# A change to a kernel

A Trainium2 kernel in raw Bass. Each change is traced through the code before it is run; then its result is given, and at the end why.

## The inputs

From the reference program:

~~~python
kernel_name = 'mk_cond_seq_d1_seqx_r4_31f89e'
~~~

The reference program's inputs, by name, type and shape:

~~~text
x: float32 [8, 512, 256]
cond_2048: float32 [8, 512]
mask_BxSx1_fk1: float32 [8, 512, 1]
L0_cond_ln_w: float32 [256]
L0_cond_ln_b: float32 [256]
L0_cond_Wq: float32 [256, 256]
L0_cond_bq: float32 [256]
L0_cond_Wk: float32 [256, 256]
L0_cond_bk: float32 [256]
L0_cond_Wv: float32 [256, 256]
L0_cond_bv: float32 [256]
L0_cond_W_emb: float32 [512, 512]
L0_cond_b_emb: float32 [512]
L0_cond_ln2_w: float32 [256]
L0_cond_ln2_b: float32 [256]
L0_cond_W_out: float32 [256, 256]
L0_cond_b_out: float32 [256]
~~~

## The kernel

This version passes the check below. Parts that the changes do not touch are left out, as marked.

~~~python
from contextlib import ExitStack
import concourse.bass as bass
from concourse import mybir
ALU = mybir.AluOpType
ACT = mybir.ActivationFunctionType
AX = mybir.AxisListType
F32 = mybir.dt.float32
F32R = mybir.dt.float32r
I32 = mybir.dt.int32
P = 128
HEADS = 8
EPS = 1e-5
MASKED = -1000000.0
LOWEST = -3.0e38
RSQRT_MAGIC = 0x5F3759DF
NEWTON = 3
NEWTON_OPS = 4
def block(nc, x, cond, mask, ln_w, ln_b, Wq, bq, Wk, bk, Wv, bv, W_emb, b_emb, ln2_w, ln2_b, W_out, b_out, out):
    B, S, D = x.shape
    TE = cond.shape[1]
    T = S // P
    C = D // P
    DH = D // HEADS
    HC = P // DH
    KE = TE // P
    ME = 2 * D // P
# ... lines 27 to 30 left out
    with ExitStack() as ctx:
        def sb(name, shape, dt=F32):
            return ctx.enter_context(nc.sbuf_tensor(name, shape, dt))
        def sem(name):
            return ctx.enter_context(nc.semaphore(name))
        bank = [ctx.enter_context(nc.psum_tensor(f"bank{n}", [P, 512], F32)) for n in range(8)]
        K_BANKS = [0, 1]
        QV_BANKS = [2, 3, 4, 5]
        KT_BANKS = [0, 1]
        YT_BANKS = [6, 7]
        QT_BANKS = [2, 3]
        ATT_BANK = 0
        XT_BANKS = [4, 5]
        O_BANKS = [0, 1]
        Y_BANKS = [1, 2, 3, 6]
        LAST_O_BANKS = [2, 3, 4, 5]
        COLS_BANK, COND_T_BANK, BIAS_COL_BANK, BIAS_ROW_BANK = 0, 1, 7, 6
        EMB_BANK = 7
        ident = sb("ident", [P, P])
        head_block = sb("head_block", [P, HC, DH])
        ones = sb("ones", [P, P], F32R)
        wk_raw = sb("wk_raw", [P, C, D])
        wk_hi, wk_lo = sb("wk_hi", [P, C, D], F32R), sb("wk_lo", [P, C, D], F32R)
        wqv_raw = sb("wqv_raw", [P, C, 2 * D])
        wqv_hi, wqv_lo = sb("wqv_hi", [P, C, 2 * D], F32R), sb("wqv_lo", [P, C, 2 * D], F32R)
        wo_raw = sb("wo_raw", [P, C, D])
        wo_hi, wo_lo = sb("wo_hi", [P, C, D], F32R), sb("wo_lo", [P, C, D], F32R)
        vectors = [("ln_w", ln_w, C), ("ln_b", ln_b, C), ("bk", bk, C), ("ln2_w", ln2_w, C), ("ln2_b", ln2_b, C),
                   ("b_emb", b_emb, ME)]
        VR = sum(rows for _, _, rows in vectors)
        vec_rows, vec_cols = sb("vec_rows", [VR, P]), sb("vec_cols", [P, VR])
        col, at = {}, 0
        for name, _, rows in vectors:
            col[name] = vec_cols[:, at:at + rows]
            at += rows
        ln_w_col, ln_b_col, bk_in, ln2_w_col, ln2_b_col, b_emb_col = (
            col[name] for name in ("ln_w", "ln_b", "bk", "ln2_w", "ln2_b", "b_emb"))
        bk_col = sb("bk_col", [P, C])
        bqv_in = sb("bqv_in", [1, 2 * D])
        bqv_row = sb("bqv_row", [1, 2 * D])
        bqv_parts = sb("bqv_parts", [P, 2 * D], F32R)
        bo_all = sb("bo_all", [P, D])
        w_emb = sb("w_emb", [P, KE, 2 * D])
        cond_sb, cond_tanh, cond_silu2 = sb("cond_sb", [B, TE]), sb("cond_tanh", [B, TE]), sb("cond_silu2", [B, TE])
        cond_T = sb("cond_T", [P, KE, B])
        emb_T = sb("emb_T", [P, ME, B])
        half_gain, half_shift = sb("half_gain", [P, C, B]), sb("half_shift", [P, C, B])
        mod_scale, mod_shift = sb("mod_scale", [P, C, B]), sb("mod_shift", [P, C, B])
# ... lines 79 to 81 left out
        stats1, mv1, var1, rstd1, newt1 = (sb("stats1", [P, T, 6]), sb("mv1", [P, T, 2]), sb("var1", [P, T]),
                                           sb("rstd1", [P, T]), sb("newt1", [P, T]))
# ... lines 84 to 100 left out
        h_hi, h_lo = sb("h_hi", [P, C, S], F32R), sb("h_lo", [P, C, S], F32R)
        last_h_hi, last_h_lo = sb("last_h_hi", [P, C, S], F32R), sb("last_h_lo", [P, C, S], F32R)
        x_in, half_x_in, mask_in, stored = sem("x_in"), sem("half_x_in"), sem("mask_in"), sem("stored")
        cond_in, wk_in, wqv_in, wo_in, rows_in, bias_rows_in, emb_in, maskcol_in, bo_in = (
            sem("cond_in"), sem("wk_in"), sem("wqv_in"), sem("wo_in"), sem("rows_in"), sem("bias_rows_in"), sem("emb_in"),
            sem("maskcol_in"), sem("bo_in"))
        ident_zero, ident_ready, consts_ready = sem("ident_zero"), sem("ident_ready"), sem("consts_ready")
        cols_mm, cols_ready = sem("cols_mm"), sem("cols_ready")
        w_hi_ready, w_lo_ready, newton_step = sem("w_hi_ready"), sem("w_lo_ready"), sem("newton_step")
        bias_col_mm, bias_row_mm, bias_step, bias_ready = (
            sem("bias_col_mm"), sem("bias_row_mm"), sem("bias_step"), sem("bias_ready"))
        cond_tanh_ready, cond_silu_ready, cond_T_mm, cond_T_ready, emb_mm, emb_step, mod_ready = (
            sem("cond_tanh_ready"), sem("cond_silu_ready"), sem("cond_T_mm"), sem("cond_T_ready"), sem("emb_mm"),
            sem("emb_step"), sem("mod_ready"))
        xT_mm, k_mm, qv_mm, kT_mm, qT_mm, att_mm, y_mm, yT_mm, o_mm = (
            sem("xT_mm"), sem("k_mm"), sem("qv_mm"), sem("kT_mm"), sem("qT_mm"), sem("att_mm"), sem("y_mm"),
# ... lines 117 to 127 left out
        mask_ready, newton1_step, rstd1_ready, newton2_step, rstd2_ready, yhat_ready, h_lo_ready, x_biased = (
            sem("mask_ready"), sem("newton1_step"), sem("rstd1_ready"), sem("newton2_step"), sem("rstd2_ready"),
            sem("yhat_ready"), sem("h_lo_ready"), sem("x_biased"))
# ... lines 131 to 133 left out
        def await_then(eng, semaphore, value):
            eng.wait_ge(semaphore, value)
            eng.sem_inc(passed, 1)
        @program.sync
        def _(sp):
            def load_x(n):
                sp.dma_start(x_all[:, bass.ds(n, 1)].rearrange("p a t d -> p (a t d)"),
                             x_rows[bass.ds(n, 1)].rearrange("a p n -> (a p) n")).then_inc(x_in, 16)
            def load_mask(n):
                sp.dma_start(mask_raw[:], mask_rows[bass.ds(n, 1)].broadcast_to([P, S])).then_inc(mask_in, 16)
            def store(n):
                sp.wait_ge(out_ready, n * C + C)
                sp.dma_start(out_rows[bass.ds(n, 1)].rearrange("a p n -> (a p) n"),
                             x_all[:, bass.ds(n, 1)].rearrange("p a t d -> p (a t d)")).then_inc(stored, 16)
            half = T // 2
            for b, arrived in enumerate((half_x_in, x_in)):
                sp.dma_start(x_all[:, 0, b * half:(b + 1) * half, :].rearrange("p t d -> p (t d)"),
                             x_rows[0][:, b * half * D:(b + 1) * half * D]).then_inc(arrived, 16)
            row = 0
            for _, vector, rows in vectors:
                sp.dma_start(vec_rows[row:row + rows, :], vector.rearrange("(c p) -> c p", p=P)).then_inc(rows_in, 16)
                row += rows
            sp.dma_start(wk_raw[:], Wk.rearrange("(c p) n -> p c n", p=P)).then_inc(wk_in, 16)
            sp.dma_start(wqv_raw[:, :, 0:D], Wq.rearrange("(c p) n -> p c n", p=P)).then_inc(wqv_in, 16)
            sp.dma_start(wqv_raw[:, :, D:2 * D], Wv.rearrange("(c p) n -> p c n", p=P)).then_inc(wqv_in, 16)
            sp.dma_start(bqv_in[:, 0:D], bq.rearrange("(a d) -> a d", a=1)).then_inc(bias_rows_in, 16)
            sp.dma_start(bqv_in[:, D:2 * D], bv.rearrange("(a d) -> a d", a=1)).then_inc(bias_rows_in, 16)
            load_mask(0)
            sp.dma_start(mask_col[:], mask.rearrange("b (p t) o -> p b (t o)", t=T)).then_inc(maskcol_in, 16)
            sp.dma_start(bo_all[:], b_out.rearrange("(a d) -> a d", a=1).broadcast_to([P, D])).then_inc(bo_in, 16)
            sp.wait_ge(x_in, 16)
            load_x(1)
            sp.dma_start(w_emb[:], W_emb.rearrange("(k p) n -> p k n", p=P)).then_inc(emb_in, 16)
            sp.dma_start(wo_raw[:], W_out.rearrange("(c p) n -> p c n", p=P)).then_inc(wo_in, 16)
            sp.wait_ge(mask_ready, 1)
            load_mask(1)
            with sp.Fori(2, B) as n:
                sp.wait_ge(x_in, n * 16)
                load_x(n)
            sp.wait_ge(mask_ready, 2)
            load_mask(2)
            with sp.Fori(3, B) as n:
                sp.wait_ge(mask_ready, n)
                load_mask(n)
                store(n - 3)
            for n in range(B - 3, B - 1):
                store(n)
            for b in range(2):
                sp.wait_ge(out_ready, C * (B - 1) + b + 1)
                tiles = slice(b * T // 2, (b + 1) * T // 2)
                sp.dma_start(out_rows[B - 1][:, tiles.start * D:tiles.stop * D],
                             x_all[:, B - 1, tiles].rearrange("p t d -> p (t d)")).then_inc(stored, 16)
            sp.wait_ge(stored, 16 * (B + 1))
        @program.tensor
        def _(pe):
            def split_product(out_ap, stationary, moving, last=None, before=None):
                for c in range(C):
                    if before is not None:
                        before(c)
                    s_hi, s_lo = stationary(c)
                    m_hi, m_lo = moving(c)
                    nc.tensor.matmul(out_ap, lhsT=s_hi, rhs=m_hi, start=c == 0, stop=False)
                    nc.tensor.matmul(out_ap, lhsT=s_hi, rhs=m_lo, start=False, stop=False)
                    ins = nc.tensor.matmul(out_ap, lhsT=s_lo, rhs=m_hi, start=False, stop=c == C - 1 and last is None)
                if last is not None:
                    if before is not None:
                        before(C)
                    ins = nc.tensor.matmul(out_ap, lhsT=last[0], rhs=last[1], start=False, stop=True)
                return ins
            def tokens(t):
                return slice(t * P, (t + 1) * P)
            def channels(c):
                return slice(c * P, (c + 1) * P)
            def first_transpose_x():
                for t in range(T):
                    pe.wait_ge(xhat_ready, t + 1)
                    for c in range(C):
                        ins = nc.tensor.transpose(bank[XT_BANKS[c]][:, tokens(t)], xhat[:, t, channels(c)], ident[:])
                        if t == T - 1:
                            ins.then_inc(xT_mm, 1)
            def transpose_x(n):
                pe.wait_ge(xhat_ready, n * T + T)
                for c in range(C):
                    for t in range(T):
                        ins = nc.tensor.transpose(bank[XT_BANKS[c]][:, tokens(t)], xhat[:, t, channels(c)], ident[:])
                    ins.then_inc(xT_mm, 1)
            def project_k(n):
                pe.wait_ge(xT_lo_ready, n * C + C)
                for m in range(C):
                    if m == 1:
                        pe.wait_ge(y_ready, n * T - T + 1)
                    split_product(bank[K_BANKS[m]][:, :],
                                  lambda c: (wk_hi[:, c, channels(m)], wk_lo[:, c, channels(m)]),
                                  lambda c: (xT_hi[:, c, :], xT_lo[:, c, :])).then_inc(k_mm, 1)
            def first_project_k_hi():
                for m in range(C):
                    for c in range(C):
                        if m == 0:
                            pe.wait_ge(xT_hi_ready, c + 1)
                        for w in (wk_hi, wk_lo):
                            nc.tensor.matmul(bank[K_BANKS[m]][:, :], lhsT=w[:, c, channels(m)], rhs=xT_hi[:, c, :],
                                             start=c == 0 and w is wk_hi, stop=False)
            def first_project_k_lo():
                pe.wait_ge(xT_lo_ready, C)
                for m in range(C):
                    for c in range(C):
                        ins = nc.tensor.matmul(bank[K_BANKS[m]][:, :], lhsT=wk_hi[:, c, channels(m)],
                                               rhs=xT_lo[:, c, :], start=False, stop=c == C - 1)
                    ins.then_inc(k_mm, 1)
            def project_qv(n, t, first):
                def await_bias(c):
                    if c == C:
                        pe.wait_ge(bias_ready, 1)
                if not first and t < 2:
                    pe.wait_ge(y_ready, n * T - T + t + 2)
                split_product(bank[QV_BANKS[t]][:, :],
                              lambda c: (xT_hi[:, c, tokens(t)], xT_lo[:, c, tokens(t)]),
                              lambda c: (wqv_hi[:, c, :], wqv_lo[:, c, :]),
                              last=(ones[:], bqv_parts[:]), before=await_bias if first and t == 0 else None).then_inc(qv_mm, 1)
            def transpose_k(n, out):
                if out:
                    pe.wait_ge(out_ready, n * C - C)
                pe.wait_ge(k_exp_ready, n * C + C)
                for t in range(T):
# ... lines 258 to 260 left out
                    if t % 2 == 1:
                        ins.then_inc(kT_mm, 1)
            def transpose_y(n, first=False):
                if first:
                    pe.wait_ge(emb_step, 1)
                pe.wait_ge(yhat_ready, n * T + T)
                for c in range(C):
# ... lines 268 to 277 left out
            def attend_k_v(n):
# ... lines 279 to 285 left out
                ins.then_inc(att_mm, 1)
            def attend_q(n, first):
                pe.wait_ge(qT_ready, n * C + C)
                for t in range(T):
# ... lines 290 to 297 left out
            def project_out_half(b):
                for t in (2 * b, 2 * b + 1):
                    ins = split_product(bank[O_BANKS[b]][:, (t % 2) * D:(t % 2 + 1) * D],
                                        lambda c: (h_hi[:, c, tokens(t)], h_lo[:, c, tokens(t)]),
                                        lambda c: (wo_hi[:, c, :], wo_lo[:, c, :]))
                ins.then_inc(o_mm, 1)
            def project_out(n):
                pe.wait_ge(h_lo_ready, n * C + C)
                pe.wait_ge(k_masked, n * C + 3 * C)
                for b in range(2):
                    project_out_half(b)
# ... lines 309 to 329 left out
            def bias_columns():
                pe.wait_ge(wk_in, 16)
                for m in range(C):
                    for c in range(C):
                        ins = nc.tensor.matmul(bank[BIAS_COL_BANK][:, m:m + 1], lhsT=wk_raw[:, c, channels(m)],
                                               rhs=ln_b_col[:, c:c + 1], start=c == 0, stop=c == C - 1)
                ins.then_inc(bias_col_mm, 1)
            def bias_row():
                pe.wait_ge(wqv_in, 32)
                for c in range(C):
                    ins = nc.tensor.matmul(bank[BIAS_ROW_BANK][0:1, :], lhsT=ln_b_col[:, c:c + 1],
                                           rhs=wqv_raw[:, c, :], start=c == 0, stop=c == C - 1)
                ins.then_inc(bias_row_mm, 1)
            def transpose_cond():
                pe.wait_ge(cond_silu_ready, 1)
                for k in range(KE):
                    ins = nc.tensor.transpose(bank[COND_T_BANK][:, k * B:(k + 1) * B], cond_silu2[:, k * P:(k + 1) * P],
                                              ident[0:B, 0:B])
                ins.then_inc(cond_T_mm, 1)
            def embed(m):
                pe.wait_ge(emb_in, 16)
                for k in range(KE):
                    ins = nc.tensor.matmul(bank[EMB_BANK][:, m * B:(m + 1) * B], lhsT=w_emb[:, k, m * P:(m + 1) * P],
                                           rhs=cond_T[:, k, :], start=k == 0, stop=k == KE - 1)
                ins.then_inc(emb_mm, 1)
            def step(i, number=2, last=False):
                first, second = number == 0, number == 1
                for t in range(T):
                    if t == 2 and number >= 2:
                        project_out(i - 2)
                    project_qv(i, t, first)
                    if second:
                        embed(t)
                transpose_k(i, number >= 2)
                if not first:
                    transpose_y(i - 1, second)
                transpose_q(i)
                attend_k_v(i)
                if not last:
                    transpose_x(i + 1)
                attend_q(i, first)
                if not last:
                    project_k(i + 1)
            pe.wait_ge(ident_ready, 1)
            pe.wait_ge(rows_in, 16 * len(vectors))
            nc.tensor.transpose(bank[COLS_BANK][:, 0:VR], vec_rows[:], ident[0:VR, 0:VR]).then_inc(cols_mm, 1)
            pe.wait_ge(cols_ready, 1)
            transpose_cond()
            first_transpose_x()
            pe.wait_ge(w_lo_ready, 1)
            pe.wait_ge(cond_T_ready, 1)
            first_project_k_hi()
            bias_row()
            bias_columns()
            first_project_k_lo()
            pe.wait_ge(w_lo_ready, 2)
            step(0, number=0)
            step(1, number=1)
# ... lines 388 to 396 left out
        def _(dve):
            def average(n, stats, mv, step_sem):
                await_then(dve, step_sem, n * 4 + 1)
                for t in range(T):
                    ins = nc.vector.bn_aggr(mv[:, t, :], stats[:, t, :])
                ins.then_inc(step_sem, 1)
            def add_eps(n, mv, var, step_sem):
                dve.wait_ge(step_sem, n * 4 + 2)
                nc.vector.tensor_scalar(var[:], mv[:, :, 1], EPS, None, ALU.add).then_inc(step_sem, 1)
            def halve_bits(n, var, bits, step_sem):
                dve.wait_ge(step_sem, n * 4 + 3)
                nc.vector.tensor_scalar(bits[:], var[:].bitcast(I32), 1, None, ALU.logical_shift_right).then_inc(step_sem, 1)
            def guess(n, bits, rstd, step_sem, seed_sem):
                dve.wait_ge(step_sem, n * 4 + 4)
                nc.vector.tensor_scalar(rstd[:].bitcast(I32), bits[:], -1.0, float(RSQRT_MAGIC), ALU.mult,
                                        ALU.add).then_inc(seed_sem, 1)
            def newton_stages(count, var, rstd, work, ready):
                def square():
                    nc.vector.tensor_tensor(work[:], rstd[:], rstd[:], ALU.mult).then_inc(newton_step, 1)
                def half_product():
                    nc.vector.scalar_tensor_tensor(out=work[:], in0=work[:], scalar=-0.5, in1=var[:], op0=ALU.mult,
                                                   op1=ALU.mult).then_inc(newton_step, 1)
                def correct():
                    return nc.vector.scalar_tensor_tensor(out=rstd[:], in0=work[:], scalar=1.5, in1=rstd[:], op0=ALU.add,
                                                          op1=ALU.mult)
                def stage(s, at):
                    if at or s:
                        dve.wait_ge(newton_step, count + 3 * s + at)
                    (square, half_product)[at]()
                def corrected(s):
                    dve.wait_ge(newton_step, count + 3 * s + 2)
                    correct().then_inc(newton_step if s < NEWTON - 1 else ready, 1)
                return [stage_of for s in range(NEWTON) for stage_of in
                        (lambda s=s: stage(s, 0), lambda s=s: stage(s, 1), lambda s=s: corrected(s))]
            def x_statistics(n, halves=False):
                if halves:
                    dve.wait_ge(half_x_in, 16)
                else:
                    dve.wait_ge(x_in, n * 16 + 16)
                for t in range(T):
                    if halves and t == T // 2:
                        dve.wait_ge(x_in, 16)
                    ins = nc.vector.bn_stats(stats1[:, t, :], x_all[:, bass.ds(n, 1), t, :].rearrange("p a d -> p (a d)"))
                ins.then_inc(ln1_step, 1)
            def x_stages(n):
                return [lambda: average(n, stats1, mv1, ln1_step), lambda: add_eps(n, mv1, var1, ln1_step),
                        lambda: halve_bits(n, var1, bits1, ln1_step), lambda: guess(n, bits1, rstd1, ln1_step, seed1)]
            def y_stages(n):
                return [lambda: average(n, stats2, mv2, ln2_step), lambda: add_eps(n, mv2, var2, ln2_step),
                        lambda: halve_bits(n, var2, bits2, ln2_step), lambda: guess(n, bits2, rstd2, ln2_step, seed2)]
            def normalise_x(n):
                dve.wait_ge(rstd1_ready, n + 1)
                for t in range(T):
                    nc.vector.tensor_scalar(xhat[:, t, :], x_all[:, bass.ds(n, 1), t, :].rearrange("p a d -> p (a d)"),
                                            mv1[:, t, 0:1], rstd1[:, t:t + 1], ALU.subtract, ALU.mult).then_inc(xhat_ready, 1)
            def rest_of_xT(n):
                for c in range(C):
                    dve.wait_ge(xT_hi_ready, n * C + c + 1)
                    nc.vector.tensor_tensor(xT_lo[:, c, :], bank[XT_BANKS[c]][:, :], xT_hi[:, c, :].bitcast(F32),
                                            ALU.subtract).then_inc(xT_lo_ready, 1)
            def mask_k(n, c):
                dve.wait_ge(mask_ready, n + 1)
                await_then(dve, k_mm, n * C + c + 1)
                nc.vector.tensor_tensor_reduce(k_exp[:, c, :], bank[K_BANKS[c]][:, :],
                                               mask_add[:].rearrange("p t s -> p (t s)"), 1.0, LOWEST,
                                               ALU.add, ALU.max, k_max[:, c:c + 1]).then_inc(k_masked, 1)
            def shift_k(n):
                dve.wait_ge(k_masked, n * C + C)
                nc.vector.tensor_tensor(k_shift[:], k_max[:], bk_col[:], ALU.add).then_inc(k_step, 1)
            def bias_k(n):
                dve.wait_ge(k_step, n + 1)
                nc.vector.tensor_tensor(k_bias[:], bk_col[:], k_shift[:], ALU.subtract).then_inc(k_bias_ready, 1)
            def shift_q(n, t):
                q = bank[QV_BANKS[t]][:, 0:D].rearrange("p (h d) -> p h d", h=HEADS)
                dve.wait_ge(qv_mm, n * T + t + 1)
                nc.vector.tensor_reduce(q_max[:, t, :], q, AX.X, ALU.max).then_inc(q_max_ready, 1)
                dve.wait_ge(q_max_ready, n * T + t + 1)
                nc.vector.tensor_tensor(q_exp[:, t, :].rearrange("p (h d) -> p h d", h=HEADS), q,
                                        q_max[:, t, :].unsqueeze(2).to_broadcast([P, HEADS, DH]),
                                        ALU.subtract).then_inc(q_shifted, 1)
            def copy_k(n):
                dve.wait_ge(kT_mm, n * 2 + 1)
                nc.vector.tensor_copy(k_sb[:, 0:2, :].rearrange("p t d -> p (t d)"), bank[KT_BANKS[0]][:, :]).then_inc(k_low_ready, 1)
            def invert_k_sum(n):
                dve.wait_ge(k_exp_ready, n * C + C)
                nc.vector.reciprocal(k_rsum[:], k_sum[:]).then_inc(rsum_ready, 1)
# ... lines 483 to 489 left out
            def y_parts(t):
                return bank[Y_BANKS[t]][:, 0:C * (P + HC)].rearrange("p (c n) -> p c n", c=C)
            def invert_q_sums(n, t):
                dve.wait_ge(y_mm, n * T + t + 1)
                nc.vector.reciprocal(q_rsum[:, t, :].rearrange("p (c h) -> p c h", c=C),
                                     y_parts(t)[:, :, P:P + HC]).then_inc(y_rsum_ready, 1)
# ... lines 496 to 501 left out
            def y_statistics(n, t):
                dve.wait_ge(y_ready, n * T + t + 1)
                ins = nc.vector.bn_stats(stats2[:, t, :], y_sb[:, t, :])
                if t == T - 1:
                    ins.then_inc(ln2_step, 1)
# ... lines 507 to 521 left out
            def last_yhat(n):
                dve.wait_ge(rstd2_ready, n + 1)
                for t in range(T):
                    nc.vector.tensor_scalar(y_sb[:, t, :], y_sb[:, t, :], mv2[:, t, 0:1], rstd2[:, t:t + 1],
                                            ALU.subtract, ALU.mult).then_inc(yhat_ready, 1)
            def last_z(n, c):
                dve.wait_ge(yT_mm, n * C + c + 1)
                nc.vector.tensor_scalar(h_full[:, c, :], bank[YT_BANKS[c]][:, :], mod_scale[:, c, n:n + 1],
                                        mod_shift[:, c, n:n + 1], ALU.mult, ALU.add).then_inc(z_ready, 1)
            def last_rest_of_h(n, c):
                dve.wait_ge(h_hi_ready, n * C + c + 1)
                nc.vector.tensor_tensor(last_h_lo[:, c, :], h_full[:, c, :], last_h_hi[:, c, :].bitcast(F32),
                                        ALU.subtract).then_inc(last_h_lo_ready, 1)
            def last_add_out(n, t):
                dve.wait_ge(o_mm, n * 2 + t + 1)
                ins = nc.vector.tensor_tensor(x_all[:, n, t, :], bank[LAST_O_BANKS[t]][:, 0:D], x_all[:, n, t, :], ALU.add)
                if t % 2:
                    ins.then_inc(out_ready, 1)
            def copy_qT(n):
                for c in range(C):
                    dve.wait_ge(qT_mm, n * C + c + 1)
                    nc.vector.tensor_copy(qT[:, c, :], bank[QT_BANKS[c]][:, :]).then_inc(qT_ready, 1)
            def gate_h(n, c):
                dve.wait_ge(tanh_ready, n * C + c + 1)
                nc.vector.scalar_tensor_tensor(out=h_full[:, c, :], in0=h_tanh[:, c, :], scalar=1.0, in1=h_full[:, c, :],
                                               op0=ALU.add, op1=ALU.mult).then_inc(h_ready, 1)
            def add_out(n, b):
                dve.wait_ge(x_biased, n + 1)
                dve.wait_ge(o_mm, n * 2 + b + 1)
                rows = x_all[:, bass.ds(n, 1), 2 * b:2 * b + 2, :].rearrange("p a t d -> p (a t d)")
                nc.vector.tensor_tensor(rows, bank[O_BANKS[b]][:, :], rows, ALU.add).then_inc(out_ready, 1)
            def rest_of_scaled(lo, raw, hi, order):
                dve.wait_ge(w_hi_ready, order)
                for c in range(C):
                    ins = nc.vector.scalar_tensor_tensor(out=lo[:, c, :], in0=raw[:, c, :], scalar=ln_w_col[:, c:c + 1],
                                                         in1=hi[:, c, :].bitcast(F32), op0=ALU.mult, op1=ALU.subtract)
                ins.then_inc(w_lo_ready, 1)
            def rest_of_wo():
                dve.wait_ge(w_hi_ready, 3)
                nc.vector.tensor_tensor(wo_lo[:], wo_raw[:], wo_hi[:].bitcast(F32), ALU.subtract).then_inc(w_lo_ready, 1)
            def copy_cols():
                dve.wait_ge(cols_mm, 1)
                nc.vector.tensor_copy(vec_cols[:], bank[COLS_BANK][:, 0:VR]).then_inc(cols_ready, 1)
            def key_bias():
                dve.wait_ge(bias_col_mm, 1)
                nc.vector.tensor_tensor(bk_col[:], bank[BIAS_COL_BANK][:, 0:C], bk_in[:], ALU.add).then_inc(bias_ready, 1)
            def query_value_bias():
                dve.wait_ge(bias_row_mm, 1)
                dve.wait_ge(bias_rows_in, 32)
                dve.wait_ge(consts_ready, 1)
                nc.vector.tensor_tensor(bqv_row[:], bank[BIAS_ROW_BANK][0:1, :], bqv_in[:], ALU.add).then_inc(bias_step, 1)
                dve.wait_ge(bias_step, 1)
                nc.vector.tensor_copy(bqv_parts[0:1, :], bqv_row[:]).then_inc(bias_step, 1)
                dve.wait_ge(bias_step, 2)
                nc.vector.tensor_tensor(bqv_parts[32:33, :], bqv_row[:], bqv_parts[0:1, :].bitcast(F32),
                                        ALU.subtract).then_inc(bias_ready, 1)
            def silu_cond():
                dve.wait_ge(cond_tanh_ready, 1)
                nc.vector.scalar_tensor_tensor(out=cond_silu2[:], in0=cond_tanh[:], scalar=1.0, in1=cond_sb[:],
                                               op0=ALU.add, op1=ALU.mult).then_inc(cond_silu_ready, 1)
            def copy_cond_T():
                dve.wait_ge(cond_T_mm, 1)
                nc.vector.tensor_copy(cond_T[:].rearrange("p k b -> p (k b)"), bank[COND_T_BANK][:, 0:KE * B]).then_inc(cond_T_ready, 1)
            def modulation():
                dve.wait_ge(emb_mm, ME)
                for m in range(ME):
                    ins = nc.vector.tensor_scalar(emb_T[:, m, :], bank[EMB_BANK][:, m * B:(m + 1) * B], 0.5, b_emb_col[:, m:m + 1],
                                                  ALU.mult, ALU.add)
                ins.then_inc(emb_step, 1)
                dve.wait_ge(emb_step, 1)
                nc.vector.tensor_scalar(half_gain[:], emb_T[:, 0:C, :], 1.0, 0.5, ALU.add, ALU.mult)
                nc.vector.tensor_scalar(half_shift[:], emb_T[:, C:2 * C, :], 0.5, None, ALU.mult).then_inc(emb_step, 1)
                dve.wait_ge(emb_step, 2)
                for c in range(C):
                    nc.vector.tensor_scalar(mod_scale[:, c, :], half_gain[:, c, :], ln2_w_col[:, c:c + 1], None, ALU.mult)
                    ins = nc.vector.scalar_tensor_tensor(out=mod_shift[:, c, :], in0=half_gain[:, c, :], scalar=ln2_b_col[:, c:c + 1],
                                                         in1=half_shift[:, c, :], op0=ALU.mult, op1=ALU.add)
                ins.then_inc(mod_ready, 1)
            def step(i, number=2, stats=True):
                first, second = number == 0, number == 1
                x_stage, y_stage = x_stages(i + 2), y_stages(i)
                shift_q(i, 0)
                shift_q(i, 1)
                normalise_x(i + 1)
                if number >= 2:
                    add_out(i - 2, 0)
                    add_out(i - 2, 1)
                shift_q(i, 2)
                shift_q(i, 3)
                if second:
                    modulation()
                copy_k(i)
                invert_k_sum(i)
                if stats:
                    x_statistics(i + 2)
                    x_stage[0]()
                if not first:
                    gate_h(i - 1, 0)
                if stats:
                    x_stage[1]()
                normalise_att(i)
                if stats:
                    x_stage[2]()
                rest_of_xT(i + 1)
                if stats:
                    x_stage[3]()
                normalise_y(i)
                if not first:
                    gate_h(i - 1, 1)
                for t in range(T):
                    y_statistics(i, t)
                mask_k(i + 1, 0)
                y_stage[0]()
                mask_k(i + 1, 1)
                y_stage[1]()
                shift_k(i + 1)
                y_stage[2]()
                bias_k(i + 1)
                y_stage[3]()
# ... lines 641 to 671 left out
            x_statistics(0, halves=True)
            for stage in x_stages(0):
                stage()
            silu_cond()
            dve.wait_ge(seed1, 1)
            newton_x = newton_stages(0, var1, rstd1, newt1, rstd1_ready)
            for stage in newton_x[:3]:
                stage()
            copy_cols()
            for stage in newton_x[3:]:
                stage()
            copy_cond_T()
            normalise_x(0)
            rest_of_scaled(wk_lo, wk_raw, wk_hi, 1)
            rest_of_xT(0)
            rest_of_scaled(wqv_lo, wqv_raw, wqv_hi, 2)
            x_statistics(1)
            for stage in x_stages(1):
                stage()
            query_value_bias()
            key_bias()
            for c in range(C):
                mask_k(0, c)
            shift_k(0)
# ... lines 696 to 704 left out
        def _(act):
            def split_hi_x(n):
                for c in range(C):
                    act.wait_ge(xT_mm, n * C + c + 1)
                    nc.scalar.activation(xT_hi[:, c, :], bank[XT_BANKS[c]][:, :], ACT.Copy).then_inc(xT_hi_ready, 1)
            def exp_k(n):
                act.wait_ge(k_bias_ready, n + 1)
                for c in range(C):
                    nc.scalar.activation(k_exp[:, c, :], k_exp[:, c, :], ACT.Exp, bias=k_bias[:, c:c + 1],
                                         accum_out=k_sum[:, c:c + 1]).then_inc(k_exp_ready, 1)
            def exp_q_and_mask_v(n, t):
                act.wait_ge(q_shifted, n * T + t + 1)
                nc.scalar.activation(q_exp[:, t, :], q_exp[:, t, :], ACT.Exp).then_inc(q_exp_ready, 1)
                nc.scalar.activation(v_sb[:, t, :], bank[QV_BANKS[t]][:, D:2 * D], ACT.Copy,
                                     scale=mask_col[:, bass.ds(n, 1), t:t + 1].rearrange("p a t -> p (a t)")).then_inc(v_ready, 1)
            def normalise_y(n):
                act.wait_ge(y_bias_ready, n + 1)
                for t in range(T):
                    nc.scalar.activation(y_sb[:, t, :], y_sb[:, t, :], ACT.Identity, scale=rstd2[:, t:t + 1],
                                         bias=y_bias[:, t:t + 1]).then_inc(yhat_ready, 1)
            def copy_k(n):
                act.wait_ge(kT_mm, n * 2 + 2)
                nc.scalar.activation(k_sb[:, 2:4, :].rearrange("p t d -> p (t d)"), bank[KT_BANKS[1]][:, :],
                                     ACT.Copy).then_inc(k_high_ready, 1)
            def copy_qT(n):
                for c in range(C):
                    act.wait_ge(qT_mm, n * C + c + 1)
                    nc.scalar.activation(qT[:, c, :], bank[QT_BANKS[c]][:, :], ACT.Copy).then_inc(qT_ready, 1)
            def modulate(n, c):
# ... lines 734 to 738 left out
            def split_hi_h(n, h_hi=h_hi):
                for c in range(C):
                    act.wait_ge(h_ready, n * C + c + 1)
                    nc.scalar.activation(h_hi[:, c, :], h_full[:, c, :], ACT.Copy).then_inc(h_hi_ready, 1)
            def step(i, first=False, second=False):
                exp_q_and_mask_v(i, 0)
                exp_q_and_mask_v(i, 1)
                if not first:
                    normalise_y(i - 1)
                exp_q_and_mask_v(i, 2)
                exp_q_and_mask_v(i, 3)
                copy_k(i)
                if second:
                    act.wait_ge(mod_ready, 1)
                if not first:
                    modulate(i - 1, 0)
                copy_qT(i)
                split_hi_x(i + 1)
                if not first:
                    modulate(i - 1, 1)
                    split_hi_h(i - 1)
                exp_k(i + 1)
            def last_step(i):
# ... lines 762 to 770 left out
                for c in range(C):
                    act.wait_ge(yT_mm, i * C + c + 1)
                    if c == 1:
                        act.wait_ge(z_ready, 1)
                    nc.scalar.activation(h_tanh[:, c, :], bank[YT_BANKS[c]][:, :], ACT.Tanh, scale=mod_scale[:, c, i:i + 1],
                                         bias=mod_shift[:, c, i:i + 1]).then_inc(tanh_ready, 1)
                split_hi_h(i, last_h_hi)
            act.dma_start(cond_sb[:], cond).then_inc(cond_in, 16)
            act.wait_ge(cond_in, 16)
            nc.scalar.activation(cond_tanh[:], cond_sb[:], ACT.Tanh, scale=0.5).then_inc(cond_tanh_ready, 1)
            act.wait_ge(cols_ready, 1)
            for arrived, raw, hi in ((16, wk_raw, wk_hi), (32, wqv_raw, wqv_hi)):
                act.wait_ge(wk_in if raw is wk_raw else wqv_in, arrived)
                for c in range(C):
                    ins = nc.scalar.activation(hi[:, c, :], raw[:, c, :], ACT.Copy, scale=ln_w_col[:, c:c + 1])
                ins.then_inc(w_hi_ready, 1)
            split_hi_x(0)
            act.wait_ge(wo_in, 16)
            nc.scalar.activation(wo_hi[:], wo_raw[:], ACT.Copy).then_inc(w_hi_ready, 1)
            act.wait_ge(maskcol_in, 16)
            exp_k(0)
            step(0, first=True)
# ... lines 793 to 797 left out
        def _(pool):
# ... lines 799 to 804 left out
            def newton(n, var, rstd, work, seed_sem, step_sem, ready_sem):
# ... lines 806 to 808 left out
                for s in range(NEWTON):
                    at = s * NEWTON_OPS
                    if s:
                        pool.wait_ge(step_sem, done * steps + at)
                    nc.gpsimd.tensor_tensor(work[:], rstd[:], rstd[:], ALU.mult).then_inc(step_sem, 1)
                    pool.wait_ge(step_sem, done * steps + at + 1)
                    nc.gpsimd.tensor_tensor(work[:], work[:], var[:], ALU.mult).then_inc(step_sem, 1)
                    await_then(pool, step_sem, done * steps + at + 2)
                    nc.gpsimd.tensor_scalar(work[:], work[:], -0.5, 1.5, ALU.mult, ALU.add).then_inc(step_sem, 1)
                    pool.wait_ge(step_sem, done * steps + at + 3)
                    ins = nc.gpsimd.tensor_tensor(rstd[:], rstd[:], work[:], ALU.mult)
                    ins.then_inc(step_sem if s < NEWTON - 1 else ready_sem, 1)
            def newton_x(n):
                newton(n, var1, rstd1, newt1, seed1, newton1_step, rstd1_ready)
            def newton_y(n):
# ... lines 824 to 828 left out
            def bias_x(n):
                pool.wait_ge(xhat_ready, n * T + T)
                rows = x_all[:, bass.ds(n, 1), :, :].rearrange("p a t d -> p (a t) d")
                nc.gpsimd.tensor_tensor(rows, rows, bo_all[:].unsqueeze(1).to_broadcast([P, T, D]), ALU.add).then_inc(x_biased, 1)
            def rest_of_h(n, h_hi=h_hi, h_lo=h_lo, chunks=C):
                for c in range(chunks):
                    pool.wait_ge(h_hi_ready, n * C + c + 1)
                    nc.gpsimd.tensor_tensor(h_lo[:, c, :], h_full[:, c, :], h_hi[:, c, :].bitcast(F32),
                                            ALU.subtract).then_inc(h_lo_ready, 1)
            def step(i, first=False, stats=True):
                prepare_mask(i + 1)
                bias_x(i + 1)
                if stats:
                    newton_x(i + 2)
                if not first:
                    rest_of_h(i - 1)
                newton_y(i)
# ... lines 846 to 869 left out
_INS = ["x", "cond_2048", "mask_BxSx1_fk1", "L0_cond_ln_w", "L0_cond_ln_b", "L0_cond_Wq", "L0_cond_bq", "L0_cond_Wk",
        "L0_cond_bk", "L0_cond_Wv", "L0_cond_bv", "L0_cond_W_emb", "L0_cond_b_emb", "L0_cond_ln2_w", "L0_cond_ln2_b",
        "L0_cond_W_out", "L0_cond_b_out"]
def kernel(**inputs):
# ... lines 874 to 878 left out
    for name in _INS:
        a = np.ascontiguousarray(inputs[name])
        arrays[f"in_{name}"] = a
        args.append(nc.dram_tensor(f"in_{name}", a.shape, mybir.dt.from_np(a.dtype), kind="ExternalInput").ap())
    shape = np.asarray(inputs["x"]).shape
    out = nc.dram_tensor("out", shape, F32, kind="ExternalOutput").ap()
# ... lines 885 to 888 left out
~~~

## The check

Each version is built for the chip and then run in the instruction-level simulator with its race detector on. The run must end, and the outputs must be finite and agree with the reference within bounds. A version can fail by a data race, a semaphore race, a deadlock, NaN or inf, wrong values, a read of memory that it has not written, or a refusal by the build. The simulator fills memory that was never written with NaN and refuses most reads of bytes that still belong to an earlier tile. The race detector takes semaphore waits and drains, with what follows from them, as order. Queue order serves between TensorE's matmuls and transposes, except in the row-tile case below; on another engine it does not order a compute instruction's write after an earlier compute instruction's read, whatever the distance. It also counts as data races, when nothing orders them, two engines on one PSUM bank and 32-partition quadrant, reads included; two matmuls from different row tiles of one tiling mode into one bank and quadrant; and two Pool instructions in which different Q7 cores both read or both write the same 16 partitions, the cores being counted from each operand's start partition. A wait on an engine's compute instruction covers its earlier compute instructions. Most reads of SBUF or PSUM bytes last written under another tensor's name are refused, padding included.

## Change 1, to the kernel above

~~~diff
--- before.py
+++ after.py
@@ -44,7 +44,7 @@
         O_BANKS = [0, 1]
         Y_BANKS = [1, 2, 3, 6]
         LAST_O_BANKS = [2, 3, 4, 5]
-        COLS_BANK, COND_T_BANK, BIAS_COL_BANK, BIAS_ROW_BANK = 0, 1, 7, 6
+        COLS_BANK, LATE_COLS_BANK, BIAS_COL_BANK, BIAS_ROW_BANK = 0, 3, 7, 6
         EMB_BANK = 7
         ident = sb("ident", [P, P])
         head_block = sb("head_block", [P, HC, DH])
@@ -55,16 +55,19 @@
         wqv_hi, wqv_lo = sb("wqv_hi", [P, C, 2 * D], F32R), sb("wqv_lo", [P, C, 2 * D], F32R)
         wo_raw = sb("wo_raw", [P, C, D])
         wo_hi, wo_lo = sb("wo_hi", [P, C, D], F32R), sb("wo_lo", [P, C, D], F32R)
-        vectors = [("ln_w", ln_w, C), ("ln_b", ln_b, C), ("bk", bk, C), ("ln2_w", ln2_w, C), ("ln2_b", ln2_b, C),
-                   ("b_emb", b_emb, ME)]
-        VR = sum(rows for _, _, rows in vectors)
-        vec_rows, vec_cols = sb("vec_rows", [VR, P]), sb("vec_cols", [P, VR])
-        col, at = {}, 0
-        for name, _, rows in vectors:
-            col[name] = vec_cols[:, at:at + rows]
-            at += rows
+        early_vectors = [("ln_w", ln_w, C), ("ln_b", ln_b, C), ("bk", bk, C)]
+        late_vectors = [("ln2_w", ln2_w, C), ("ln2_b", ln2_b, C), ("b_emb", b_emb, ME)]
+        EARLY, LATE = (sum(rows for _, _, rows in v) for v in (early_vectors, late_vectors))
+        early_rows, early_cols = sb("early_rows", [EARLY, P]), sb("early_cols", [P, EARLY])
+        late_rows, late_cols = sb("late_rows", [LATE, P]), sb("late_cols", [P, KE * B + LATE])
+        col = {}
+        for vectors, cols, at in ((early_vectors, early_cols, 0), (late_vectors, late_cols, KE * B)):
+            for name, _, rows in vectors:
+                col[name] = cols[:, at:at + rows]
+                at += rows
         ln_w_col, ln_b_col, bk_in, ln2_w_col, ln2_b_col, b_emb_col = (
             col[name] for name in ("ln_w", "ln_b", "bk", "ln2_w", "ln2_b", "b_emb"))
+        cond_T = late_cols[:, 0:KE * B].rearrange("p (k b) -> p k b", k=KE)
         bk_col = sb("bk_col", [P, C])
         bqv_in = sb("bqv_in", [1, 2 * D])
         bqv_row = sb("bqv_row", [1, 2 * D])
@@ -72,7 +75,6 @@
         bo_all = sb("bo_all", [P, D])
         w_emb = sb("w_emb", [P, KE, 2 * D])
         cond_sb, cond_tanh, cond_silu2 = sb("cond_sb", [B, TE]), sb("cond_tanh", [B, TE]), sb("cond_silu2", [B, TE])
-        cond_T = sb("cond_T", [P, KE, B])
         emb_T = sb("emb_T", [P, ME, B])
         half_gain, half_shift = sb("half_gain", [P, C, B]), sb("half_shift", [P, C, B])
         mod_scale, mod_shift = sb("mod_scale", [P, C, B]), sb("mod_shift", [P, C, B])
@@ -101,16 +103,16 @@
         h_hi, h_lo = sb("h_hi", [P, C, S], F32R), sb("h_lo", [P, C, S], F32R)
         last_h_hi, last_h_lo = sb("last_h_hi", [P, C, S], F32R), sb("last_h_lo", [P, C, S], F32R)
         x_in, half_x_in, mask_in, stored = sem("x_in"), sem("half_x_in"), sem("mask_in"), sem("stored")
-        cond_in, wk_in, wqv_in, wo_in, rows_in, bias_rows_in, emb_in, maskcol_in, bo_in = (
-            sem("cond_in"), sem("wk_in"), sem("wqv_in"), sem("wo_in"), sem("rows_in"), sem("bias_rows_in"), sem("emb_in"),
+        cond_in, wk_in, wq_in, wv_in, wo_in, early_in, late_in, bias_rows_in, emb_in, maskcol_in, bo_in = (
+            sem("cond_in"), sem("wk_in"), sem("wq_in"), sem("wv_in"), sem("wo_in"), sem("early_in"), sem("late_in"), sem("bias_rows_in"), sem("emb_in"),
             sem("maskcol_in"), sem("bo_in"))
         ident_zero, ident_ready, consts_ready = sem("ident_zero"), sem("ident_ready"), sem("consts_ready")
         cols_mm, cols_ready = sem("cols_mm"), sem("cols_ready")
         w_hi_ready, w_lo_ready, newton_step = sem("w_hi_ready"), sem("w_lo_ready"), sem("newton_step")
         bias_col_mm, bias_row_mm, bias_step, bias_ready = (
             sem("bias_col_mm"), sem("bias_row_mm"), sem("bias_step"), sem("bias_ready"))
-        cond_tanh_ready, cond_silu_ready, cond_T_mm, cond_T_ready, emb_mm, emb_step, mod_ready = (
-            sem("cond_tanh_ready"), sem("cond_silu_ready"), sem("cond_T_mm"), sem("cond_T_ready"), sem("emb_mm"),
+        cond_tanh_ready, cond_silu_ready, late_cols_mm, late_cols_ready, emb_mm, emb_step, mod_ready = (
+            sem("cond_tanh_ready"), sem("cond_silu_ready"), sem("late_cols_mm"), sem("late_cols_ready"), sem("emb_mm"),
             sem("emb_step"), sem("mod_ready"))
         xT_mm, k_mm, qv_mm, kT_mm, qT_mm, att_mm, y_mm, yT_mm, o_mm = (
             sem("xT_mm"), sem("k_mm"), sem("qv_mm"), sem("kT_mm"), sem("qT_mm"), sem("att_mm"), sem("y_mm"),
@@ -145,19 +147,23 @@
                 sp.wait_ge(out_ready, n * C + C)
                 sp.dma_start(out_rows[bass.ds(n, 1)].rearrange("a p n -> (a p) n"),
                              x_all[:, bass.ds(n, 1)].rearrange("p a t d -> p (a t d)")).then_inc(stored, 16)
+            def load_vectors(vectors, row_tile, arrived):
+                row = 0
+                for _, vector, rows in vectors:
+                    sp.dma_start(row_tile[row:row + rows, :], vector.rearrange("(c p) -> c p", p=P)).then_inc(arrived, 16)
+                    row += rows
             half = T // 2
             for b, arrived in enumerate((half_x_in, x_in)):
                 sp.dma_start(x_all[:, 0, b * half:(b + 1) * half, :].rearrange("p t d -> p (t d)"),
                              x_rows[0][:, b * half * D:(b + 1) * half * D]).then_inc(arrived, 16)
-            row = 0
-            for _, vector, rows in vectors:
-                sp.dma_start(vec_rows[row:row + rows, :], vector.rearrange("(c p) -> c p", p=P)).then_inc(rows_in, 16)
-                row += rows
+            load_vectors(early_vectors, early_rows, early_in)
             sp.dma_start(wk_raw[:], Wk.rearrange("(c p) n -> p c n", p=P)).then_inc(wk_in, 16)
-            sp.dma_start(wqv_raw[:, :, 0:D], Wq.rearrange("(c p) n -> p c n", p=P)).then_inc(wqv_in, 16)
-            sp.dma_start(wqv_raw[:, :, D:2 * D], Wv.rearrange("(c p) n -> p c n", p=P)).then_inc(wqv_in, 16)
+            sp.dma_start(wqv_raw[:, :, 0:D], Wq.rearrange("(c p) n -> p c n", p=P)).then_inc(wq_in, 16)
+            sp.dma_start(wqv_raw[:, :, D:2 * D], Wv.rearrange("(c p) n -> p c n", p=P)).then_inc(wv_in, 16)
             sp.dma_start(bqv_in[:, 0:D], bq.rearrange("(a d) -> a d", a=1)).then_inc(bias_rows_in, 16)
             sp.dma_start(bqv_in[:, D:2 * D], bv.rearrange("(a d) -> a d", a=1)).then_inc(bias_rows_in, 16)
+            sp.dma_start(cond_sb[:], cond).then_inc(cond_in, 16)
+            load_vectors(late_vectors, late_rows, late_in)
             load_mask(0)
             sp.dma_start(mask_col[:], mask.rearrange("b (p t) o -> p b (t o)", t=T)).then_inc(maskcol_in, 16)
             sp.dma_start(bo_all[:], b_out.rearrange("(a d) -> a d", a=1).broadcast_to([P, D])).then_inc(bo_in, 16)
@@ -244,6 +250,8 @@
                 def await_bias(c):
                     if c == C:
                         pe.wait_ge(bias_ready, 1)
+                if first and t == 1:
+                    pe.wait_ge(late_cols_ready, 1)
                 if not first and t < 2:
                     pe.wait_ge(y_ready, n * T - T + t + 2)
                 split_product(bank[QV_BANKS[t]][:, :],
@@ -335,17 +343,20 @@
                                                rhs=ln_b_col[:, c:c + 1], start=c == 0, stop=c == C - 1)
                 ins.then_inc(bias_col_mm, 1)
             def bias_row():
-                pe.wait_ge(wqv_in, 32)
-                for c in range(C):
-                    ins = nc.tensor.matmul(bank[BIAS_ROW_BANK][0:1, :], lhsT=ln_b_col[:, c:c + 1],
-                                           rhs=wqv_raw[:, c, :], start=c == 0, stop=c == C - 1)
+                for b, arrived in enumerate((wq_in, wv_in)):
+                    pe.wait_ge(arrived, 16)
+                    half = slice(b * D, (b + 1) * D)
+                    for c in range(C):
+                        ins = nc.tensor.matmul(bank[BIAS_ROW_BANK][0:1, half], lhsT=ln_b_col[:, c:c + 1],
+                                               rhs=wqv_raw[:, c, half], start=c == 0, stop=c == C - 1)
                 ins.then_inc(bias_row_mm, 1)
-            def transpose_cond():
+            def transpose_late():
                 pe.wait_ge(cond_silu_ready, 1)
+                pe.wait_ge(late_in, 16 * len(late_vectors))
                 for k in range(KE):
-                    ins = nc.tensor.transpose(bank[COND_T_BANK][:, k * B:(k + 1) * B], cond_silu2[:, k * P:(k + 1) * P],
-                                              ident[0:B, 0:B])
-                ins.then_inc(cond_T_mm, 1)
+                    nc.tensor.transpose(bank[LATE_COLS_BANK][:, k * B:(k + 1) * B], cond_silu2[:, k * P:(k + 1) * P], ident[0:B, 0:B])
+                nc.tensor.transpose(bank[LATE_COLS_BANK][:, KE * B:KE * B + LATE], late_rows[:],
+                                    ident[0:LATE, 0:LATE]).then_inc(late_cols_mm, 1)
             def embed(m):
                 pe.wait_ge(emb_in, 16)
                 for k in range(KE):
@@ -371,16 +382,15 @@
                 if not last:
                     project_k(i + 1)
             pe.wait_ge(ident_ready, 1)
-            pe.wait_ge(rows_in, 16 * len(vectors))
-            nc.tensor.transpose(bank[COLS_BANK][:, 0:VR], vec_rows[:], ident[0:VR, 0:VR]).then_inc(cols_mm, 1)
+            pe.wait_ge(early_in, 16 * len(early_vectors))
+            nc.tensor.transpose(bank[COLS_BANK][:, 0:EARLY], early_rows[:], ident[0:EARLY, 0:EARLY]).then_inc(cols_mm, 1)
             pe.wait_ge(cols_ready, 1)
-            transpose_cond()
+            bias_row()
             first_transpose_x()
             pe.wait_ge(w_lo_ready, 1)
-            pe.wait_ge(cond_T_ready, 1)
             first_project_k_hi()
-            bias_row()
             bias_columns()
+            transpose_late()
             first_project_k_lo()
             pe.wait_ge(w_lo_ready, 2)
             step(0, number=0)
@@ -561,7 +571,7 @@
                 nc.vector.tensor_tensor(wo_lo[:], wo_raw[:], wo_hi[:].bitcast(F32), ALU.subtract).then_inc(w_lo_ready, 1)
             def copy_cols():
                 dve.wait_ge(cols_mm, 1)
-                nc.vector.tensor_copy(vec_cols[:], bank[COLS_BANK][:, 0:VR]).then_inc(cols_ready, 1)
+                nc.vector.tensor_copy(early_cols[:], bank[COLS_BANK][:, 0:EARLY]).then_inc(cols_ready, 1)
             def key_bias():
                 dve.wait_ge(bias_col_mm, 1)
                 nc.vector.tensor_tensor(bk_col[:], bank[BIAS_COL_BANK][:, 0:C], bk_in[:], ALU.add).then_inc(bias_ready, 1)
@@ -579,9 +589,9 @@
                 dve.wait_ge(cond_tanh_ready, 1)
                 nc.vector.scalar_tensor_tensor(out=cond_silu2[:], in0=cond_tanh[:], scalar=1.0, in1=cond_sb[:],
                                                op0=ALU.add, op1=ALU.mult).then_inc(cond_silu_ready, 1)
-            def copy_cond_T():
-                dve.wait_ge(cond_T_mm, 1)
-                nc.vector.tensor_copy(cond_T[:].rearrange("p k b -> p (k b)"), bank[COND_T_BANK][:, 0:KE * B]).then_inc(cond_T_ready, 1)
+            def copy_late_cols():
+                dve.wait_ge(late_cols_mm, 1)
+                nc.vector.tensor_copy(late_cols[:], bank[LATE_COLS_BANK][:, 0:KE * B + LATE]).then_inc(late_cols_ready, 1)
             def modulation():
                 dve.wait_ge(emb_mm, ME)
                 for m in range(ME):
@@ -602,7 +612,8 @@
                 x_stage, y_stage = x_stages(i + 2), y_stages(i)
                 shift_q(i, 0)
                 shift_q(i, 1)
-                normalise_x(i + 1)
+                if not first:
+                    normalise_x(i + 1)
                 if number >= 2:
                     add_out(i - 2, 0)
                     add_out(i - 2, 1)
@@ -611,6 +622,8 @@
                 if second:
                     modulation()
                 copy_k(i)
+                if first:
+                    normalise_x(i + 1)
                 invert_k_sum(i)
                 if stats:
                     x_statistics(i + 2)
@@ -672,24 +685,21 @@
             x_statistics(0, halves=True)
             for stage in x_stages(0):
                 stage()
-            silu_cond()
+            copy_cols()
             dve.wait_ge(seed1, 1)
-            newton_x = newton_stages(0, var1, rstd1, newt1, rstd1_ready)
-            for stage in newton_x[:3]:
+            for stage in newton_stages(0, var1, rstd1, newt1, rstd1_ready):
                 stage()
-            copy_cols()
-            for stage in newton_x[3:]:
-                stage()
-            copy_cond_T()
             normalise_x(0)
             rest_of_scaled(wk_lo, wk_raw, wk_hi, 1)
+            query_value_bias()
+            silu_cond()
             rest_of_xT(0)
             rest_of_scaled(wqv_lo, wqv_raw, wqv_hi, 2)
+            copy_late_cols()
+            key_bias()
             x_statistics(1)
             for stage in x_stages(1):
                 stage()
-            query_value_bias()
-            key_bias()
             for c in range(C):
                 mask_k(0, c)
             shift_k(0)
@@ -775,15 +785,15 @@
                     nc.scalar.activation(h_tanh[:, c, :], bank[YT_BANKS[c]][:, :], ACT.Tanh, scale=mod_scale[:, c, i:i + 1],
                                          bias=mod_shift[:, c, i:i + 1]).then_inc(tanh_ready, 1)
                 split_hi_h(i, last_h_hi)
-            act.dma_start(cond_sb[:], cond).then_inc(cond_in, 16)
+            act.wait_ge(cols_ready, 1)
+            for arrived, raw, hi in (((wk_in,), wk_raw, wk_hi), ((wq_in, wv_in), wqv_raw, wqv_hi)):
+                for weights_in in arrived:
+                    act.wait_ge(weights_in, 16)
+                for c in range(C):
+                    ins = nc.scalar.activation(hi[:, c, :], raw[:, c, :], ACT.Copy, scale=ln_w_col[:, c:c + 1])
+                ins.then_inc(w_hi_ready, 1)
             act.wait_ge(cond_in, 16)
             nc.scalar.activation(cond_tanh[:], cond_sb[:], ACT.Tanh, scale=0.5).then_inc(cond_tanh_ready, 1)
-            act.wait_ge(cols_ready, 1)
-            for arrived, raw, hi in ((16, wk_raw, wk_hi), (32, wqv_raw, wqv_hi)):
-                act.wait_ge(wk_in if raw is wk_raw else wqv_in, arrived)
-                for c in range(C):
-                    ins = nc.scalar.activation(hi[:, c, :], raw[:, c, :], ACT.Copy, scale=ln_w_col[:, c:c + 1])
-                ins.then_inc(w_hi_ready, 1)
             split_hi_x(0)
             act.wait_ge(wo_in, 16)
             nc.scalar.activation(wo_hi[:], wo_raw[:], ACT.Copy).then_inc(w_hi_ready, 1)
~~~

### Trace

1. The diff, in order.
 - Bank names: `COND_T_BANK` (1) goes; `LATE_COLS_BANK` is 3.
 - `vec_rows`/`vec_cols` split into `early_rows`/`early_cols` (ln_w, ln_b, bk) and `late_rows`/`late_cols` (ln2_w, ln2_b, b_emb). `cond_T` becomes a view of `late_cols`.
 - Semaphores: `wqv_in` becomes `wq_in` and `wv_in`; `rows_in` becomes `early_in` and `late_in`; `cond_T_mm`/`cond_T_ready` become `late_cols_mm`/`late_cols_ready`.
 - SP: vector loads split; the `cond_sb` load moves here from ACT.
 - PE: `project_qv` gains a wait at first, t == 1; `bias_row` works in halves and moves up; `transpose_late` replaces `transpose_cond`; one wait is removed.
 - DVE: prologue reordered; in step 0 `normalise_x(1)` moves after `copy_k(0)`.
 - ACT: the cond tanh moves after the weight splits.

2. Shapes. Two `YT_BANKS` indexed by c give C = 2, so D = 256; four `QV_BANKS` give T = 4; ME = 4. EARLY = 2+2+2 = 6 and LATE = 2+2+4 = 8. The `at` loop starts at 0 and at KE*B, so the late names lie at columns KE*B to KE*B+8. Does KE*B+8 fit 512 fp32 columns of bank 3? If TE is 2048, as the name `cond_2048` suggests, KE = 16 and only a B of 32 or more would fail. At B = 32, `x_all` would take 128 KiB per partition, `w_emb` 32, three [B, TE] tensors 24 and the weights 24. That is 208 KiB before anything else, and the Trainium skill gives about 208 KiB usable. The passing kernel therefore has a smaller B, and the bank holds the tile.

3. SP loads. `early_in` receives three increments of 16 and PE waits for `16 * len(early_vectors)` = 48, the full count. `late_in` is also 48, waited in `transpose_late`. `wq_in` and `wv_in` get 16 each; both PE and ACT wait for both before reading their halves. `cond_in` gets 16 from SP and ACT waits 16. DVE's `silu_cond` reads `cond_sb` without its own `cond_in` wait, but it waits `cond_tanh_ready`, which ACT raises after `cond_in`. Ordered.

4. First transpose: `early_rows[:]` with `ident[0:6, 0:6]` into bank 0 columns 0:6. DVE's `copy_cols` writes `early_cols` and raises `cols_ready`. PE waits for that before anything reuses bank 0. ACT reads `ln_w_col` after `cols_ready`; DVE's `rest_of_scaled` reads it after `w_hi_ready`, which follows. `key_bias` reads `bk_in` after `bias_col_mm`, which PE raises after `cols_ready`. All have writers and waits.

5. `bias_row`, now before `first_transpose_x`. It writes bank 6, row 0, columns 0:256 then 256:512. The second half's `start` clears the written bits of the whole bank and quadrant; does this spoil the first half? Bits are cleared, not data, and the first half's group is already finished, so its sum stays. The increment sits on the last matmul. DVE reads bank 6 after `bias_row_mm`. The next printed writer of bank 6 is `Y_BANKS[3]` territory in step 0, and PE waits `bias_ready` 1 in the first `project_qv`. That increment comes from `query_value_bias`, whose read of bank 6 is older. `key_bias` raises `bias_ready` too, but later on the same FIFO engine, so value 1 still means the query bias.

6. `transpose_late` writes bank 3 between `first_project_k_hi` and `first_project_k_lo`. Could it clear the K accumulation? K uses banks 0 and 1; `bias_columns` uses bank 7. A clear reaches one bank only, so the partial sums survive. All transposes in it start at partition 0, so no second row tile arises. Nothing printed uses bank 3 earlier. DVE's `copy_late_cols` reads it after `late_cols_mm`; PE's next writer is `project_qv(0, 1)` into `QV_BANKS[1]` = 3, preceded by the new `pe.wait_ge(late_cols_ready, 1)`. The copy covers exactly the KE*B+8 columns that the transposes filled.

7. Removed `cond_T_ready` wait: it kept K's bank 1 apart from the cond copy. Bank 1 no longer holds cond, so the need went with it. `embed` in step 1 reads `cond_T`, written by DVE; PE passed `late_cols_ready` in step 0. `modulation` reads `b_emb_col` after `emb_mm` 4, hence after that copy as well. `cond_T[:, k, :]` is contiguous in B.

8. Prologue deadlock check. DVE: `copy_cols` needs only `cols_mm`. Newton needs `seed1`, raised by DVE itself, and its counts 3*s+at are unchanged by merging the two loops. `normalise_x(0)` raises `xhat_ready` to 4. `rest_of_scaled(wk_lo...)` needs `w_hi_ready` 1: ACT after `cols_ready`, `wk_in`. `query_value_bias` needs `bias_row_mm`: PE before its x transposes, needing only DMAs and `cols_ready`. `silu_cond` needs the tanh, which on ACT precedes `split_hi_x(0)` and needs only DMAs and `cols_ready`. `rest_of_xT(0)` needs `xT_hi_ready`: ACT after PE's `xT_mm`, from `xhat_ready`. `copy_late_cols` needs PE past `first_project_k_hi`: `w_lo_ready` 1, `xT_hi_ready` 2 and `cond_silu_ready`, all raised already. `key_bias` needs `bias_col_mm`, earlier on PE. `mask_k(0)` needs `first_project_k_lo`, which needs `xT_lo_ready` 2, raised. No cycle.

9. `key_bias` reads bank 7; who writes it next? `embed(0)` in step 1. PE in step 0 waits `k_exp_ready` 2, which follows `k_bias_ready` from DVE after `key_bias`. Its `bk_col` is read by `shift_k` after a wait on `k_masked`, raised by later DVE instructions, so it is covered.

10. Step 0 with `normalise_x(1)` after `copy_k(0)`. Does `kT_mm` 1 depend on xhat of sequence 1? PE's order is `project_qv` four times, `transpose_k(0)`, `transpose_q`, `attend_k_v`, then `transpose_x(1)`, the first to wait `xhat_ready` 8. `transpose_k(0)` waits `k_exp_ready` 2, raised by ACT's `exp_k(0)` before its step 0. Pool's `bias_x(1)` waits 8 and simply starts later; its `prepare_mask(1)` comes before it. No cycle in the printed lines.

11. Hazards of that move. `xhat` is overwritten after PE's old reads: DVE has already waited `qv_mm`, later on PE. The new neighbour is `x_statistics(2)` and `average(2)`, which writes `mv1` that `normalise_x(1)` read. Queue order alone would not serve, so is there a wait? `average` waits `ln1_step` 9, raised by the last `bn_stats`, issued after `normalise_x(1)`; a wait on it covers the earlier read. `guess(2)` writes `rstd1` later in the chain. The move of `x_statistics(1)` likewise keeps its wait `ln1_step` 5 behind `normalise_x(0)`.

12. The partly omitted bodies (`attend_k_v`, `attend_q`, `transpose_k`, `newton`, `prepare_mask` and the like) are not altered by the diff. Two more semaphores and a few dozen bytes of padding are the growth.

13. Weighing: no fault was found. The riskiest new access is `transpose_late` and `copy_late_cols` in bank 3, shared with `QV_BANKS[1]`. It is closed by `pe.wait_ge(late_cols_ready, 1)` at t == 1. The second risk, `mv1` reuse after the moved `normalise_x(1)`, is closed by the `ln1_step` wait. The forecast is a pass, with some doubt left for unseen lines.

Verdict before the run: it passes the check (chance of passing: 88 in 100).

### Result

The version passed the check.

## Why change 1 passed

A near version failed with a semaphore race:

~~~text
SemaphoreRace: PE (I-145) waits for semaphore $106 wqv_in >= 16, which can be met by SP (I-58) (incremented it to 16) and also by SP (I-59) (incremented it to 32): on hardware the wait may pass after either.
~~~

From that version to this one (the hunks that bear on the fault; 2 others are left out):

~~~diff
--- before.py
+++ after.py
@@ -104,6 +104,6 @@
         last_h_hi, last_h_lo = sb("last_h_hi", [P, C, S], F32R), sb("last_h_lo", [P, C, S], F32R)
         x_in, half_x_in, mask_in, stored = sem("x_in"), sem("half_x_in"), sem("mask_in"), sem("stored")
-        cond_in, wk_in, wqv_in, wo_in, early_in, late_in, bias_rows_in, emb_in, maskcol_in, bo_in = (
-            sem("cond_in"), sem("wk_in"), sem("wqv_in"), sem("wo_in"), sem("early_in"), sem("late_in"), sem("bias_rows_in"), sem("emb_in"),
+        cond_in, wk_in, wq_in, wv_in, wo_in, early_in, late_in, bias_rows_in, emb_in, maskcol_in, bo_in = (
+            sem("cond_in"), sem("wk_in"), sem("wq_in"), sem("wv_in"), sem("wo_in"), sem("early_in"), sem("late_in"), sem("bias_rows_in"), sem("emb_in"),
             sem("maskcol_in"), sem("bo_in"))
         ident_zero, ident_ready, consts_ready = sem("ident_zero"), sem("ident_ready"), sem("consts_ready")
@@ -159,6 +159,6 @@
             load_vectors(early_vectors, early_rows, early_in)
             sp.dma_start(wk_raw[:], Wk.rearrange("(c p) n -> p c n", p=P)).then_inc(wk_in, 16)
-            sp.dma_start(wqv_raw[:, :, 0:D], Wq.rearrange("(c p) n -> p c n", p=P)).then_inc(wqv_in, 16)
-            sp.dma_start(wqv_raw[:, :, D:2 * D], Wv.rearrange("(c p) n -> p c n", p=P)).then_inc(wqv_in, 16)
+            sp.dma_start(wqv_raw[:, :, 0:D], Wq.rearrange("(c p) n -> p c n", p=P)).then_inc(wq_in, 16)
+            sp.dma_start(wqv_raw[:, :, D:2 * D], Wv.rearrange("(c p) n -> p c n", p=P)).then_inc(wv_in, 16)
             sp.dma_start(bqv_in[:, 0:D], bq.rearrange("(a d) -> a d", a=1)).then_inc(bias_rows_in, 16)
             sp.dma_start(bqv_in[:, D:2 * D], bv.rearrange("(a d) -> a d", a=1)).then_inc(bias_rows_in, 16)
@@ -344,6 +344,6 @@
                 ins.then_inc(bias_col_mm, 1)
             def bias_row():
-                for b in range(2):
-                    pe.wait_ge(wqv_in, 16 * b + 16)
+                for b, arrived in enumerate((wq_in, wv_in)):
+                    pe.wait_ge(arrived, 16)
                     half = slice(b * D, (b + 1) * D)
                     for c in range(C):
@@ -784,6 +787,7 @@
                 split_hi_h(i, last_h_hi)
             act.wait_ge(cols_ready, 1)
-            for arrived, raw, hi in ((16, wk_raw, wk_hi), (32, wqv_raw, wqv_hi)):
-                act.wait_ge(wk_in if raw is wk_raw else wqv_in, arrived)
+            for arrived, raw, hi in (((wk_in,), wk_raw, wk_hi), ((wq_in, wv_in), wqv_raw, wqv_hi)):
+                for weights_in in arrived:
+                    act.wait_ge(weights_in, 16)
                 for c in range(C):
                     ins = nc.scalar.activation(hi[:, c, :], raw[:, c, :], ACT.Copy, scale=ln_w_col[:, c:c + 1])
~~~

The place that could most easily have broken is the split of the Wq and Wv wait, because `bias_row` now starts on the Wq half before Wv has arrived. In the near version both loads raised `wqv_in`, and PE waited `pe.wait_ge(wqv_in, 16 * b + 16)`, so its first wait was for 16. The message names that wait: `wqv_in >= 16` can be met by SP (I-58) or by SP (I-59); the Wq and Wv loads are the two instructions that raise `wqv_in` in the near version, so passing it does not show that the columns `0:D` have landed.

Here each load has its own semaphore, `.then_inc(wq_in, 16)` and `.then_inc(wv_in, 16)`, and PE runs `pe.wait_ge(arrived, 16)` for each half. One increment alone can meet each wait. ACT, which reads all of `wqv_raw`, waits for both. The DMA skill page carries the rule for the chip: two DMAs in flight on one semaphore can fill each other's count, so a wait for only one of them needs a semaphore that the other does not raise. The old wait for 32, the sum of both, was sound.

The other reuse, bank 3, is held by `pe.wait_ge(late_cols_ready, 1)` before `project_qv(0, 1)`. The two hunks left out of the near diff are not printed; the message names only `wqv_in`.

The trace in hindsight. The forecast was right. Step 3 decided the semaphores: one load, one increment of 16, one wait per half; it did not say that a shared count would race. Steps 6 and 7 closed banks 3 and 1, and step 11 the `mv1` reuse.

Step 12 is right in "Two more semaphores": `wqv_in` and `rows_in` became `wq_in`, `wv_in`, `early_in` and `late_in`, and the `cond_T` pair was only renamed. It is false in "a few dozen bytes of padding": `early_rows` and `late_rows` replace the single `vec_rows`, and a tile of fewer partitions still takes its bytes on all 128, so the second row tile of 128 fp32 values adds 512 bytes per partition. The pass shows that this fits.

Step 2 took TE from the name `cond_2048` and inferred a smaller B, a guess; the pass settles that the tile fits. Step 10 is limited to printed lines; the run settles that doubt.

To carry over. When a consumer is changed to start after the first of several DMAs that raise one semaphore, check whether its partial count can be met by a later DMA's increments; a wait for the full sum is sound, and a partial wait needs a semaphore of its own unless the later increments are ordered after the wait or after the increments that it counts.
